# A change to a kernel

A Trainium2 kernel in Tile for eight cores. Each change is traced through the code before it is run; then its result is given, and at the end why.

## The inputs

From the reference program:

~~~python
kernel_name = 'mk_seq_preln_d1_jaxref_r8_125019'
_drawn_inputs = setup_float32
def setup_float32(seed: int=0):
    np.random.seed(seed)
    _w = jnp.asarray
    def _L0_attn_setup():
        import jax, jax.numpy as jnp
        import numpy as np
        B, S, HID = (1, 256, 512)
        NH, NKV = (32, 8)
        HD = HID // NH
        GROUPS = NH // NKV
        ROPE_THETA = 10000.0
        def _rope_cos_sin(seq_len, head_dim, dtype=jnp.float32):
            inv_freq = 1.0 / ROPE_THETA ** (jnp.arange(0, head_dim, 2, dtype=jnp.float32) / head_dim)
            t = jnp.arange(seq_len, dtype=jnp.float32)
            freqs = jnp.outer(t, inv_freq)
            emb = jnp.concatenate([freqs, freqs], axis=-1)
            return (jnp.cos(emb).astype(dtype), jnp.sin(emb).astype(dtype))
        def _rotate_half(x):
            x1, x2 = jnp.split(x, 2, axis=-1)
            return jnp.concatenate([-x2, x1], axis=-1)
        def _apply_rope(x, cos, sin):
            return x * cos[None, None] + _rotate_half(x) * sin[None, None]
        key = jax.random.key(0)
        k1, k2, k3, k4, k5 = jax.random.split(key, 5)
        return {'hidden_states': jax.random.normal(k1, (B, S, HID), jnp.float32), 'Wq': jax.random.normal(k2, (NH * HD, HID), jnp.float32) * 0.02, 'Wk': jax.random.normal(k3, (NKV * HD, HID), jnp.float32) * 0.02, 'Wv': jax.random.normal(k4, (NKV * HD, HID), jnp.float32) * 0.02, 'Wo': jax.random.normal(k5, (HID, NH * HD), jnp.float32) * 0.02}
    _L0_attn_in = _L0_attn_setup()
    def _L0_ffn_setup():
        import jax, jax.numpy as jnp
        import numpy as np
        HIDDEN = 512
        INTER = 1376
        key = jax.random.key(0)
        k0, k1, k2, k3 = jax.random.split(key, 4)
        scale_h = 1.0 / np.sqrt(HIDDEN)
        scale_i = 1.0 / np.sqrt(INTER)
        return {'x': jax.random.normal(k0, (4, 32, HIDDEN), dtype=jnp.float32), 'w_gate': jax.random.normal(k1, (INTER, HIDDEN), dtype=jnp.float32) * scale_h, 'w_up': jax.random.normal(k2, (INTER, HIDDEN), dtype=jnp.float32) * scale_h, 'w_down': jax.random.normal(k3, (HIDDEN, INTER), dtype=jnp.float32) * scale_i}
    _L0_ffn_in = _L0_ffn_setup()
    _d = {'L0_attn_hidden_states': _L0_attn_in['hidden_states'], 'L0_attn_Wq': _L0_attn_in['Wq'], 'L0_attn_Wk': _L0_attn_in['Wk'], 'L0_attn_Wv': _L0_attn_in['Wv'], 'L0_attn_Wo': _L0_attn_in['Wo'], 'L0_ffn_w_gate': _L0_ffn_in['w_gate'], 'L0_ffn_w_up': _L0_ffn_in['w_up'], 'L0_ffn_w_down': _L0_ffn_in['w_down']}
    _x0 = _d['L0_attn_hidden_states']
    _d['L0_attn_hidden_states'] = jax.random.normal(jax.random.fold_in(jax.random.key(0), 1), (2, 1024, 512), dtype=_x0.dtype)
    del _x0
    return _d
def setup_float32(seed=0):
    import zlib
    import numpy as np
    out = dict(_drawn_inputs(seed))
    spreads = {}
    factors = {'L0_attn_Wq': 8.0, 'L0_attn_Wk': 8.0, 'L0_attn_Wv': 2.691, 'L0_attn_Wo': 2.788}
    for name, (base, spread) in spreads.items():
        noise = np.random.default_rng([zlib.crc32(name.encode()), seed]).standard_normal(out[name].shape)
        drawn = base * np.exp(spread * noise) if base else spread * noise
        out[name] = jnp.asarray(drawn.astype(out[name].dtype))
    for name, factor in factors.items():
        out[name] = (out[name] * factor).astype(out[name].dtype)
    return out
def setup_inputs():
    return {k: jnp.asarray(v).astype(jnp.bfloat16) for k, v in setup_float32(0).items()}
~~~

## The kernel

This version passes the check below.

~~~python
from contextlib import ExitStack
import numpy as np
import ml_dtypes
from concourse import bass, mybir
from concourse.libnrt import PhysicalAddress, get_dma_mask_from_physical, logical_to_physical_core_id
F32 = mybir.dt.float32
BF = mybir.dt.bfloat16
FP = mybir.dt.float16
I32 = mybir.dt.int32
AF = mybir.ActivationFunctionType
OP = mybir.AluOpType
AX = mybir.AxisListType
NEG = -1.0e9
GUESS = 28.0
THRESH = 0.2495
GROUPS = [list(range(8))]
def input_shard_spec():
    return {"L0_attn_hidden_states": ("core_a", None, None)}
def _tables():
    inv = 1.0 / 10000.0 ** (np.arange(0, 16, 2, dtype=np.float32) / 16.0)
    t = np.arange(1024, dtype=np.float32)
    fr = np.outer(t, inv)
    cos = np.concatenate([np.cos(fr), np.cos(fr)], -1)
    sin = np.concatenate([-np.sin(fr), np.sin(fr)], -1)
    cs = np.stack([cos, sin], 1).astype(np.float16)
    kcs = np.ascontiguousarray(cs.reshape(8, 128, 2, 16).transpose(1, 2, 0, 3))
    qcs = np.ascontiguousarray(cs.reshape(2, 128, 4, 2, 16).transpose(2, 1, 3, 0, 4))
    v = np.arange(32)
    p = np.arange(128)
    L = np.zeros((4, 128, 128), np.float32)
    for i in range(4):
        m = (4 * v[:, None] + i < p[None]) & (p[None] <= 4 * v[:, None] + i + 4)
        L[i] = np.tile(np.where(m, NEG, 0.0), (4, 1))
    R = np.tile(np.where(v[:, None] >= v[None], 1.0, 0.0), (4, 1))
    tt = np.arange(128)
    kk = np.arange(512)
    M = np.stack([np.where(kk[None] <= 4 * tt[:, None] + i, 0.0, NEG) for i in range(4)])
    pos = 4 * tt[None] + np.arange(4)[:, None]
    sh = np.select([pos < 1, pos < 2, pos < 4, pos < 8, pos < 16, pos < 32], [0.0, 6.0, 11.0, 16.0, 20.0, 24.0], GUESS) / 8.0
    G = np.stack([sh, -sh], -1).astype(np.float32)
    bf = ml_dtypes.bfloat16
    return G, kcs, qcs, L.astype(bf), R.astype(bf), M.astype(bf), np.eye(128, dtype=np.float32)
def kernel(tc, ins, outs):
    nc = tc.nc
    x = ins["L0_attn_hidden_states"]
    wq, wk, wv, wo = (ins["L0_attn_W" + s] for s in "qkvo")
    wg, wu, wd = ins["L0_ffn_w_gate"], ins["L0_ffn_w_up"], ins["L0_ffn_w_down"]
    out = outs[0]
    pid = nc.partition_id()
    own = pid % 4
    G_h, kcs_h, qcs_h, L_h, R_h, M_h, eye = _tables()
    dram = lambda a, n: nc.inline_tensor(a, name=n)
    kcs_d, qcs_d = dram(kcs_h, "kcs_d"), dram(qcs_h, "qcs_d")
    G_d = dram(G_h, "G_d")
    L_d, R_d, M_d = dram(L_h, "L_d"), dram(R_h, "R_d"), dram(M_h, "M_d")
    eyef_d = dram(eye.astype(np.float16), "eyef_d")
    eyeb_d = dram(eye.astype(ml_dtypes.bfloat16), "eyeb_d")
    with ExitStack() as es:
        sb = es.enter_context(tc.sbuf_pool(name="sb", bufs=1))
        wk_ = es.enter_context(tc.sbuf_pool(name="wk", bufs=2))
        pp = es.enter_context(tc.sbuf_pool(name="pp", bufs=4))
        sps = es.enter_context(tc.psum_pool(name="sps", bufs=3))
        spo = es.enter_context(tc.psum_pool(name="spo", bufs=1))
        spm = es.enter_context(tc.psum_pool(name="spm", bufs=1))
        def wide(dt=F32):
            return sps.tile([128, 2, 512 if dt == F32 else 1024], dt, name="S", tag="S")
        def bank(shape, dt=F32, big=False):
            if big:
                return sps.tile(shape, dt, name="S", tag="S")
            return spm.tile(shape, dt, name="mp", tag="misc")
        xT = sb.tile([128, 4, 1024], BF, name="xT")
        wkvT = sb.tile([128, 4, 256], BF, name="wkvT")
        wqT = sb.tile([128, 4, 512], BF, name="wqT")
        woT = sb.tile([128, 4, 512], BF, name="woT")
        wgT = sb.tile([128, 4, 1376], BF, name="wgT")
        wuT = sb.tile([128, 4, 1376], BF, name="wuT")
        wdT = sb.tile([128, 11, 512], BF, name="wdT")
        xo = sb.tile([128, 2, 512], BF, name="xo")
        kcs = sb.tile([128, 2, 8, 16], FP, name="kcs")
        qcs = sb.tile([128, 2, 2, 16], FP, name="qcs")
        Lm = sb.tile([128, 128], BF, name="Lm")
        Rm = sb.tile([128, 32], BF, name="Rm")
        Mk = sb.tile([128, 512], BF, name="Mk")
        idf = sb.tile([128, 128], FP, name="idf")
        idb = sb.tile([128, 128], BF, name="idb")
        onesb = sb.tile([128, 128], BF, name="onesb")
        Gs = sb.tile([128, 2, 2], F32, name="Gs")
        mhalf = sb.tile([128, 4], F32, name="mhalf")
        x0 = x[0]
        xor = x0.rearrange("(c t four) h -> t c (four h)", c=2, four=4)[:, :, bass.ds(own * 512, 512)]
        nc.vector.memset(mhalf[:], -0.5)
        nc.vector.memset(Gs[:, 1, 0:1], GUESS / 8.0)
        nc.vector.memset(Gs[:, 1, 1:2], -GUESS / 8.0)
        hot = sb.tile([128, 512], BF, name="hot")
        junk = sb.tile([128, 4], F32, name="junk")
        nc.vector.memset(onesb[:], 1.0 / 512.0)
        nc.vector.memset(hot[:], 0.0)
        nc.sync.dma_start_transpose(wkvT[:, :, 0:128], wk[:, :])
        nc.sync.dma_start_transpose(wqT[:], wq[:, :])
        nc.sync.dma_start_transpose(xT[:, :, 0:512], x0[0:512, :])
        nc.sync.dma_start_transpose(wkvT[:, :, 128:256], wv[:, :])
        nc.sync.dma_start_transpose(xT[:, :, 512:1024], x0[512:1024, :])
        nc.sync.dma_start(Mk[:], M_d.rearrange("i t k -> t i k")[:, bass.ds(own, 1), :])
        nc.sync.dma_start(Lm[:], L_d.rearrange("i t k -> t i k")[:, bass.ds(own, 1), :])
        nc.sync.dma_start(Rm[:], R_d[:])
        nc.sync.dma_start(idb[:], eyeb_d[:])
        nc.sync.dma_start_transpose(woT[:], wo[:, :])
        nc.sync.dma_start_transpose(wgT[:], wg[:, :])
        nc.sync.dma_start_transpose(wuT[:], wu[:, :])
        nc.sync.dma_start_transpose(wdT[:, 0:10, :], wd[:, 0:1280])
        nc.sync.dma_start_transpose(wdT[:, 10:11, :], wd[:, 1248:1376])
        nc.scalar.dma_start(xo[:, 0:1, :], xor[:, 0:1, :])
        nc.gpsimd.dma_start(idf[:], eyef_d[:])
        nc.gpsimd.dma_start(qcs[:], qcs_d.rearrange("i t a c d -> t i (a c d)")[:, bass.ds(own, 1), :])
        nc.gpsimd.dma_start(kcs[:], kcs_d[:])
        nc.gpsimd.dma_start(xo[:, 1:2, :], xor[:, 1:2, :])
        nc.gpsimd.dma_start(Gs[:, 0:1, :], G_d.rearrange("i t k -> t i k")[:, bass.ds(own, 1), :])
        KT = [sb.tile([128, 2, 512], FP, name=f"KT{b}") for b in range(2)]
        V = [sb.tile([128, 4, 8, 32], BF, name=f"V{b}") for b in range(2)]
        ktok = [sb.tile([128, 4, 8, 32], FP, name=f"ktok{b}") for b in range(2)]
        qtok = [sb.tile([128, 32, 32], FP, name=f"qtok{c}") for c in range(2)]
        qsel = [sb.tile([128, 2, 4, 32], FP, name=f"qsel{c}") for c in range(2)]
        for b in range(2):
            nc.vector.memset(qtok[b][:, :, 16:32], 0.0)
            nc.vector.memset(qsel[b][:, :, :, 16:32], 0.0)
            nc.vector.memset(ktok[b][:, :, :, 17:32], 0.0)
            nc.vector.memset(ktok[b][:, :, :, 16:17], 32.0)
            nc.vector.memset(V[b][:, :, :, 17:32], 0.0)
            nc.vector.memset(V[b][:, :, :, 16:17], 1.0)
        class Stats:
            def __init__(self, n, name):
                self.n = n
                self.st = sb.tile([128, n, 6], F32, name=name + "_st")
                self.mv = sb.tile([128, n, 2], F32, name=name + "_mv")
                self.rs = sb.tile([128, n], F32, name=name + "_rs")
            def bn(self, k, src):
                nc.vector.bn_stats(self.st[:, k, :], src)
            def rstd(self):
                for k in range(self.n):
                    nc.vector.bn_aggr(self.mv[:, k, :], self.st[:, k, :])
                nc.vector.tensor_scalar(self.rs[:], self.mv[:, :, 1], 1e-5, None, OP.add)
                nc.gpsimd.tensor_tensor(self.rs[:], self.rs[:], mhalf[:, 0:self.n], OP.pow)
                return self
        wC = sb.tile([128, 4, 256], FP, name="wkvC")
        def centred(a, eng):
            cs = slice(128 * a, 128 * a + 128)
            mp = wide()
            for c in range(4):
                nc.tensor.matmul(mp[:, 0, 0:128], onesb[:], wkvT[:, c, cs], start=c == 0, stop=c == 3)
            yield
            mean = mp[:, 0, 0:128]
            if eng is nc.gpsimd:
                wm = sb.tile([128, 128], F32, name="wm")
                nc.scalar.copy(wm[:], mean)
                mean = wm[:]
            eng.tensor_tensor(wC[:, :, cs], wkvT[:, :, cs], mean.unsqueeze(1).to_broadcast([128, 4, 128]), OP.subtract)
        def kv_project(b, pv, a):
            cs = slice(128 * a, 128 * a + 128)
            for k in range(4):
                kt = 4 * b + k
                for c in range(4):
                    nc.tensor.matmul(pv[:, k, cs], xT[:, c, kt * 128:(kt + 1) * 128], wC[:, c, cs],
                                     start=c == 0 and k % 2 == 0 and a == 0, stop=c == 3, skip_group_check=True)
        kraws = [sb.tile([128, 4, 8, 16], FP, name=f"kraw{b}") for b in range(2)]
        kcss = [sb.tile([128, 2, 4, 16], FP, name=f"kcs{b}") for b in range(2)]
        def kv_rope(b, eng, lo, n):
            ks = slice(lo, lo + n)
            kraw = kraws[b]
            t1 = sb.tile([128, n, 8, 16], FP, name=f"kt1{b}{lo}")
            t2 = sb.tile([128, n, 8, 16], FP, name=f"kt2{b}{lo}")
            eng.tensor_tensor(t1[:], kraw[:, ks], kcss[b][:, 0, ks, :].unsqueeze(2).to_broadcast([128, n, 8, 16]), OP.mult)
            for d, s in ((slice(0, 8), slice(8, 16)), (slice(8, 16), slice(0, 8))):
                eng.tensor_tensor(t2[:, :, :, d], kraw[:, ks, :, s], kcss[b][:, 1, ks, d].unsqueeze(2).to_broadcast([128, n, 8, 8]), OP.mult)
            eng.tensor_tensor(ktok[b][:, ks, :, 0:16], t1[:], t2[:], OP.add)
        def k_transpose(b, tp):
            for h in range(2):
                for k in range(4):
                    nc.tensor.transpose(tp[:, h, k, :], ktok[b][:, k, 4 * h:4 * h + 4, :], idf[:])
        sq = [sb.tile([128, 4, 512], BF, name=f"xsq{b}") for b in range(2)]
        krs = [sb.tile([128, 4], F32, name=f"krs{b}") for b in range(2)]
        def square(b, c, eng):
            src = xT[:, c, 512 * b:512 * b + 512]
            if eng is nc.scalar:
                nc.scalar.activation(sq[b][:, c], src, AF.Square)
            else:
                eng.tensor_tensor(sq[b][:, c], src, src, OP.mult)
        def sums(b, a, st):
            for k in range(4):
                for c in range(4):
                    src = sq[b][:, c, k * 128:(k + 1) * 128] if a else xT[:, c, 512 * b + k * 128:512 * b + (k + 1) * 128]
                    nc.tensor.matmul(st[:, b, a, k:k + 1], src, onesb[:, 0:1], start=b == 0 and a == 0 and k == 0 and c == 0, stop=c == 3, skip_group_check=True)
        def krstd(b, st):
            m, rs = sb.tile([128, 4], F32, name=f"km{b}"), krs[b]
            nc.vector.tensor_copy(m[:], st[:, b, 0, :])
            yield
            nc.vector.tensor_tensor(m[:], m[:], m[:], OP.mult)
            yield
            nc.vector.scalar_tensor_tensor(rs[:], st[:, b, 1, :], 1e-5, m[:], OP.add, OP.subtract)
            nc.gpsimd.tensor_tensor(rs[:], rs[:], mhalf[:], OP.pow)
        def kscale(b, eng):
            eng.tensor_tensor(kcss[b][:], kcs[:, :, 4 * b:4 * b + 4, :], krs[b][:].unsqueeze(1).unsqueeze(3).to_broadcast([128, 2, 4, 16]), OP.mult)
        def v_out(b, pv):
            for k in range(4):
                nc.scalar.activation(V[b][:, k, :, 0:16], pv[:, k, 128:256].rearrange("p (g d) -> p g d", d=16), AF.Identity, scale=krs[b][:, k:k + 1])
        wq5 = wqT[:].rearrange("p k (h g j d) -> p k h j g d", h=2, g=4, j=4)
        def transpose4(src, dt, idt, name):
            tp = bank([128, 4, 128], dt)
            for k in range(4):
                nc.tensor.transpose(tp[:, k, :], src[:, k * 128:(k + 1) * 128], idt[:])
            t = wk_.tile([128, 4, 128], dt, name=name)
            nc.vector.tensor_copy(t[:], tp[:])
            yield
            return t
        def q_norm(c, st):
            xn = wk_.tile([128, 512], FP, name="xn")
            nc.vector.tensor_scalar(xn[:], xo[:, c, :], st.mv[:, 0, 0:1], st.rs[:, 0:1], OP.subtract, OP.mult)
            return xn
        def q_project(c, xnT):
            mp = bank([128, 32, 16], F32, True)
            for h in range(2):
                for k in range(4):
                    nc.tensor.matmul(mp[:, 16 * h:16 * h + 16, :].rearrange("p (j g) d -> p j g d", g=4), xnT[:, k, :], wq5[:, k, h],
                                     start=k == 0 and h == 0, stop=k == 3, skip_group_check=True)
            return mp
        def q_out(c, mp):
            qraw = wk_.tile([128, 32, 16], FP, name="qraw")
            sq = wk_.tile([128, 32, 16], F32, name="sq")
            nc.scalar.copy(qraw[:], mp[:])
            nc.scalar.activation(sq[:], mp[:], AF.Square)
            return qraw, sq
        def q_rope(c, qraw):
            q = qtok[c]
            t1 = wk_.tile([128, 32, 16], FP, name="qo1")
            t2 = wk_.tile([128, 32, 16], FP, name="qo2")
            nc.vector.tensor_tensor(t1[:], qraw[:], qcs[:, 0, c, :].unsqueeze(1).to_broadcast([128, 32, 16]), OP.mult)
            yield
            for d, s in ((slice(0, 8), slice(8, 16)), (slice(8, 16), slice(0, 8))):
                nc.vector.tensor_tensor(t2[:, :, d], qraw[:, :, s], qcs[:, 1, c, d].unsqueeze(1).to_broadcast([128, 32, 8]), OP.mult)
                yield
            nc.vector.tensor_tensor(q[:, :, 0:16], t1[:], t2[:], OP.add)
        def q_back(c, sq):
            q, big = qtok[c], c == 0
            n2 = wk_.tile([128, 32], F32, name="n2")
            top = wk_.tile([128, 1], F32, name="top")
            sel = wk_.tile([128, 32], F32, name="sel")
            qs = wk_.tile([128, 2, 4, 64], FP, name="qs")
            nc.vector.tensor_reduce(n2[:], sq[:], AX.X, OP.add)
            nc.vector.tensor_reduce(top[:], n2[:], AX.X, OP.max)
            yield
            nc.vector.scalar_tensor_tensor(qs[:].rearrange("p h j (g d) -> p (h j g) d", d=16), n2[:].unsqueeze(2).to_broadcast([128, 32, 16]), top[:],
                                           q[:, :, 0:16], OP.is_ge, OP.mult)
            nc.vector.tensor_tensor(qs[:, :, 0:2], qs[:, :, 0:2], qs[:, :, 2:4], OP.add)
            nc.vector.tensor_tensor(qsel[c][:, :, :, 0:16], qs[:, :, 0].rearrange("p h (g d) -> p h g d", d=16),
                                    qs[:, :, 1].rearrange("p h (g d) -> p h g d", d=16), OP.add)
            nc.vector.tensor_scalar(sel[:], n2[:], top[:], None, OP.is_ge)
            yield
            tp = bank([128, 2, 128], FP)
            for h in range(2):
                nc.tensor.transpose(tp[:, h, :], qsel[c][:, h], idf[:])
            pass
            qsT = wk_.tile([128, 2, 128], FP, name="qsT")
            nc.vector.tensor_copy(qsT[:], tp[:])
            yield
            mx = wk_.tile([128, 2], F32, name="smx")
            for kb in range(c + 1):
                if kb:
                    yield
                S = bank([128, 512], F32)
                for h in range(2):
                    nc.tensor.matmul(S[:], qsT[:, h, :], KT[kb][:, h, :], start=h == 0, stop=h == 1)
                if kb == c:
                    tr = wk_.tile([128, 512], BF, name="trash")
                    nc.vector.tensor_tensor_reduce(tr[:], S[:], Mk[:], 1.0, NEG * 4, OP.add, OP.max, mx[:, kb:kb + 1])
                else:
                    nc.vector.tensor_reduce(mx[:, kb:kb + 1], S[:], AX.X, OP.max)
            if c == 1:
                nc.vector.tensor_tensor(mx[:, 0:1], mx[:, 0:1], mx[:, 1:2], OP.max)
            nc.vector.tensor_scalar(mx[:, 0:1], mx[:, 0:1], -1.0 / 32.0, Gs[:, c, 0:1], OP.mult, OP.add)
            nc.vector.tensor_scalar(q[:, :, 16], sel[:], mx[:, 0:1], Gs[:, c, 1:2], OP.mult, OP.add)
            yield
            return (yield from q_transpose(c, False))
        def q_transpose(c, big):
            q = qtok[c]
            QT = wk_.tile([128, 2, 4, 128], FP, name="QT")
            tp = bank([128, 2, 4, 128], FP, big)
            for h in range(2):
                for j in range(4):
                    nc.tensor.transpose(tp[:, h, j, :], q[:, 16 * h + 4 * j:16 * h + 4 * j + 4, :], idf[:])
            for h in range(2):
                nc.vector.tensor_copy(QT[:, h], tp[:, h])
            yield
            return QT
        fl = sb.tile([128, 2, 2, 4, 4], F32, name="fl")
        def flag():
            mn = sb.tile([128, 1], BF, name="flm")
            bad = sb.tile([1, 1], I32, name="flb")
            nc.vector.tensor_reduce(mn[:], fl[:].rearrange("p c h j g -> p (c h j g)"), AX.X, OP.min)
            yield
            mp = bank([1, 1], F32, True)
            nc.tensor.matmul(mp[:], mn[:], onesb[:, 0:1], start=True, stop=True)
            nc.vector.tensor_scalar(bad[:], mp[:], THRESH, None, OP.is_lt)
            return nc.values_load(bad[0:1, 0:1], min_val=0, max_val=1)
        def true_max(c):
            q = qtok[c]
            nc.vector.memset(q[:, :, 16:17], 0.0)
            QT = run(q_transpose(c, True))
            ml = sb.tile([128, c + 1, 32], F32, name=f"ml{c}")
            for hd in range(32):
                h, j, gg = hd // 16, hd // 4 % 4, hd % 4
                r = slice(32 * gg, 32 * gg + 32)
                for kb in range(c + 1):
                    S = bank([128, 512], F32, True)
                    nc.tensor.matmul(S[:], QT[r, h, j, :], KT[kb][r, h, :], start=True, stop=True, tile_position=(32 * gg, 0), skip_group_check=True)
                    tr = wk_.tile([128, 512], BF, name="trash")
                    if kb == c:
                        nc.vector.tensor_tensor_reduce(tr[:], S[:], Mk[:], 1.0, NEG * 4, OP.add, OP.max, ml[:, kb, hd:hd + 1])
                    else:
                        nc.vector.tensor_reduce(ml[:, kb, hd:hd + 1], S[:], AX.X, OP.max)
            if c == 1:
                nc.vector.tensor_tensor(ml[:, 0, :], ml[:, 0, :], ml[:, 1, :], OP.max)
            nc.vector.tensor_scalar(q[:, :, 16], ml[:, 0, :], -1.0 / 32.0, None, OP.mult)
            return run(q_transpose(c, True))
        class Attention:
            def __init__(self, c, QT, checked=True):
                self.c, self.QT, self.checked = c, QT, checked
                self.A = wk_.tile([128, 32, 16], FP, name="A")
                self.P = {}
                self.rounds = [(h, kt) for h in range(2) for kt in range(4 * c + 4)]
            def W(self, kt):
                return 128 - max(0, 32 * (kt - 4 * self.c))
            def scores(self, h, kt, warm=False):
                W, QT = self.W(kt), self.QT
                diag = kt >= 4 * self.c
                S2 = [wide() for _ in range(2)]
                if warm:
                    nc.tensor.matmul(S2[0][:, 0, :], onesb[:], hot[:], start=True, stop=True, skip_group_check=True)
                for m in range(2 if diag else 1):
                    for gg in range(4):
                        r = slice(32 * gg, 32 * gg + 32)
                        Sv = S2[gg // 2][:, gg % 2, 0:4 * W].rearrange("p (j w) -> p j w", w=W)
                        if m == 0:
                            nc.tensor.matmul(Sv, KT[kt // 4][r, h, (kt % 4) * 128:(kt % 4 + 1) * 128], QT[r, h, :, 128 - W:128],
                                             start=True, stop=not diag, tile_position=(32 * gg, 0), skip_group_check=True)
                        else:
                            nc.tensor.matmul(Sv[:, :, 0:32], Lm[r, :], Rm[r, :].unsqueeze(1).to_broadcast([32, 4, 32]),
                                             start=False, stop=True, tile_position=(32 * gg, 0), skip_group_check=True)
                P = pp.tile([128, 4, 512], BF, name="P")
                self.P[h, kt] = P
                for gp in range(2):
                    nc.scalar.activation(P[:, 2 * gp:2 * gp + 2, 0:4 * W], S2[gp][:, :, 0:4 * W], AF.Exp, scale=0.25)
            def values(self, h, kt):
                W = self.W(kt)
                if kt == 0:
                    self.O = spo.tile([128, 4, 128], F32, name="O")
                P = self.P.pop((h, kt))
                last = kt == 4 * self.c + 3
                for gg in range(4):
                    nc.tensor.matmul(self.O[32 * gg:32 * gg + 32, :, 128 - W:128], V[kt // 4][:, kt % 4, 4 * h + gg, :],
                                     P[:, gg, 0:4 * W].rearrange("p (j w) -> p j w", w=W),
                                     start=kt == 0, stop=last, tile_position=(0, 32 * gg), skip_group_check=True)
                if last:
                    self.Os = wk_.tile([128, 4, 128], BF, name="Os")
                    nc.vector.tensor_copy(self.Os[:], self.O[:])
                    return self.normalise(h, self.Os, self.checked)
            def normalise(self, h, Os, checked=True):
                tp = bank([128, 4, 4, 32], BF)
                for j in range(4):
                    nc.tensor.transpose(tp[:, j, :, :], Os[:, j, :], idb[:])
                pass
                rl = wk_.tile([128, 4, 4], F32, name="rl")
                nc.vector.reciprocal(rl[:], tp[:, :, :, 16])
                if checked:
                    t = wk_.tile([128, 4, 4], F32, name="rlc")
                    nc.gpsimd.tensor_scalar(t[:], rl[:], 1.0e26, None, OP.is_le)
                    nc.gpsimd.tensor_scalar(fl[:, self.c, h], rl[:], 1.0e-30, None, OP.is_ge)
                    nc.gpsimd.tensor_tensor(fl[:, self.c, h], fl[:, self.c, h], t[:], OP.mult)
                nc.vector.tensor_tensor(self.A[:, 16 * h:16 * h + 16, :].rearrange("p (g j) d -> p j g d", j=4),
                                        tp[:, :, :, 0:16], rl[:].unsqueeze(3).to_broadcast([128, 4, 4, 16]), OP.mult)
                yield
        ys = [Stats(1, f"sy{c}") for c in range(2)]
        def rest(c, A, yo, tail):
            y = sb.tile([128, 512], F32, name=f"y{c}")
            yn = sb.tile([128, 512], FP, name=f"yn{c}")
            yield from rest_a(c, A, y, yn, tail)
            yield
            yield from rest_b(c, y, yn, yo, tail)
        def rest_a(c, A, y, yn, tail):
            AT = yield from transpose4(A[:].rearrange("p h d -> p (h d)"), FP, idf, "AT")
            mp = bank([128, 512], F32, tail)
            if tail:
                nc.tensor.matmul(mp[:], idb[:], xo[:, c, :], start=True, stop=False)
            for k in range(4):
                nc.tensor.matmul(mp[:], AT[:, k, :], woT[:, k, :], start=k == 0 and not tail, stop=k == 3)
            st = ys[c]
            if tail:
                yield
                st.bn(0, mp[:])
                nc.scalar.copy(y[:], mp[:])
            else:
                nc.vector.tensor_tensor(y[:], mp[:], xo[:, c, :], OP.add)
                st.bn(0, y[:])
            mv, rs = st.rstd().mv, st.rs
            nc.vector.tensor_scalar(yn[:], y[:], mv[:, 0, 0:1], rs[:, 0:1], OP.subtract, OP.mult)
            yield
        def rest_b(c, y, yn, yo, tail):
            ynT = yield from transpose4(yn, FP, idf, "ynT")
            hT = wk_.tile([128, 11, 128], BF, name="hT")
            if not tail:
                nc.vector.memset(wdT[0:32, 10, :], 0.0)
            def gate_up(t0, n):
                busy[0] = True
                if tail:
                    S = wide()
                    gp, up = (S[:, i, 0:n * 128].rearrange("p (m t) -> p m t", t=128) for i in range(2))
                else:
                    S = bank([128, 4, 128])
                    gp, up = S[:, 0:n], S[:, 2:2 + n]
                for w, ps in ((wgT, gp), (wuT, up)):
                    for m in range(n):
                        s = 1248 if t0 + m == 10 else (t0 + m) * 128
                        for k in range(4):
                            nc.tensor.matmul(ps[:, m, :], w[:, k, s:s + 128], ynT[:, k, :],
                                             start=k == 0 and m == 0 and (tail or w is wgT), stop=k == 3, skip_group_check=True)
                return n, gp, up
            def act(t0, n, gp, up):
                th = wk_.tile([128, 4, 128], BF, name="th")
                nc.scalar.activation(th[:, 0:n, :], gp, AF.Tanh, scale=0.5 if tail else 1.0)
                if tail:
                    a = wk_.tile([128, 4, 128], BF, name="sgb")
                    u = wk_.tile([128, 4, 128], BF, name="sgu")
                    nc.scalar.activation(u[:, 0:n, :], up, AF.Copy, scale=0.5)
                    nc.vector.scalar_tensor_tensor(a[:, 0:n, :], th[:, 0:n, :], 1.0, gp, OP.add, OP.mult)
                    nc.vector.tensor_tensor(hT[:, t0:t0 + n, :], a[:, 0:n, :], u[:, 0:n, :], OP.mult)
                else:
                    a = wk_.tile([128, 4, 128], BF, name="sgb")
                    nc.vector.scalar_tensor_tensor(a[:, 0:n, :], th[:, 0:n, :], 1.0, gp, OP.add, OP.mult)
                    nc.vector.tensor_tensor(hT[:, t0:t0 + n, :], a[:, 0:n, :], up, OP.mult)
            if tail:
                parts = [(t0, gate_up(t0, n)) for t0, n in ((0, 4), (4, 4), (8, 2), (10, 1))]
                for t0, p in parts:
                    act(t0, *p)
                for h in range(2):
                    mp = bank([128, 256], F32, h == 1)
                    hs = slice(256 * h, 256 * h + 256)
                    for m in range(11):
                        nc.tensor.matmul(mp[:], hT[:, m, :], wdT[:, m, hs], start=m == 0, stop=m == 10)
                    nc.vector.tensor_tensor(yo[c][:, hs], mp[:], y[:, hs], OP.add)
                    yield
                return
            else:
                last = None
                for t0 in range(0, 11, 2):
                    n, gp, up = gate_up(t0, min(2, 11 - t0))
                    gu = wk_.tile([128, 2, 2, 128], BF, name="gu")
                    nc.vector.tensor_scalar(gu[:, 0, 0:n], gp, 0.5, None, OP.mult)
                    nc.vector.tensor_copy(gu[:, 1, 0:n], up)
                    if last:
                        act(*last)
                    last = (t0, n, gu[:, 0, 0:n], gu[:, 1, 0:n])
                    yield
                act(*last)
                yield
            mp = bank([128, 512], F32, True)
            for m in range(11):
                nc.tensor.matmul(mp[:], hT[:, m, :], wdT[:, m, :], start=m == 0, stop=m == 10)
                if m % 3 == 2 or m == 10:
                    yield
            nc.vector.tensor_tensor(yo[c][:], mp[:], y[:], OP.add)
        yo = [sb.tile([128, 512], BF, name=f"yo{c}") for c in range(2)]
        rc = [sb.tile([128, 8, 512], BF, name=f"rc{c}") for c in range(2)]
        def send(cc, c, hs, k):
            dv = out.rearrange("b (c t i) h -> c t b i h", c=2, i=4)[c]
            for arm in tc.SwitchCoreId([mybir.EngineType.Pool, mybir.EngineType.SP], n=128):
                base = arm.logical - arm.logical % 8
                me = arm.logical % 8
                phys = [logical_to_physical_core_id(base + r, 0, trn_type="TRN2") for r in range(8)]
                masks = [get_dma_mask_from_physical(phys[r], phys[0]) for r in range(8)]
                if me:
                    pa = PhysicalAddress.from_phys(phys[0])
                    cc.remote_dma(rc[c][:, me, hs], yo[c][:, hs], remote_sem=cc.sems[k], pid=pa.pnc, routing_id=pa.rid, dma_engine_mask=masks[me])
                else:
                    cc.wait_entry_barrier(synchronizes=[rc[c][:, :, hs]])
                    nc.sync.dma_start(out=dv[:, 0, 0, hs], in_=yo[c][:, hs])
                    cc.wait_inc(cc.sems[k], sum(bin(masks[r]).count("1") for r in range(1, 8)), acquire=[rc[c][:, :, hs]])
                    nc.sync.dma_start(out=dv[:, 0, 1:4, hs], in_=rc[c][:, 1:4, hs])
                    nc.sync.dma_start(out=dv[:, 1, :, hs], in_=rc[c][:, 4:8, hs])
        def run(g):
            while True:
                try:
                    next(g)
                except StopIteration as e:
                    return e.value
        class Filler:
            def __init__(self):
                self.q, self.out, self.urgent, self.held = [], {}, [], None
            def add(self, key, g):
                self.q.append((key, g))
            def step(self):
                if not self.q and not self.urgent:
                    return False
                if self.urgent and not self.held:
                    self.q.insert(0, (None, self.urgent.pop(0)))
                key, g = self.q[0]
                try:
                    self.held = next(g)
                except StopIteration as e:
                    self.out[key] = e.value
                    self.q.pop(0)
                    self.held = None
                return True
            def drain(self):
                while self.step():
                    pass
        ENG = {mybir.EngineType.PE, mybir.EngineType.Activation, mybir.EngineType.DVE, mybir.EngineType.Pool}
        def heat(n):
            warm = spo.tile([128, 512], F32, name="O")
            for _ in range(n):
                nc.tensor.matmul(warm[:], onesb[:], hot[:], start=True, stop=True, skip_group_check=True)
        sx0, sx1 = Stats(1, "sx0"), Stats(1, "sx1")
        def side1(qb):
            tp = bank([128, 2, 4, 128], FP)
            k_transpose(1, tp)
            nc.vector.tensor_copy(KT[1][:], tp[:].rearrange("p h k t -> p h (k t)"))
            yield
            return (yield from qb)
        es.enter_context(tc.manual_schedule(engines=ENG))
        if True:
            heat(8)
            nc.scalar.activation(junk[:], mhalf[:], AF.Exp)
            sx0.bn(0, xo[:, 0, :])
            sx0.rstd()
            w = centred(0, nc.vector)
            next(w)
            run(w)
            xn0 = q_norm(0, sx0)
            heat(2)
            xnT0 = run(transpose4(xn0, FP, idf, "xnT"))
            heat(1)
            mp0 = q_project(0, xnT0)
            sx1.bn(0, xo[:, 1, :])
            sx1.rstd()
            qraw0, sq0 = q_out(0, mp0)
            xn1 = q_norm(1, sx1)
            for c in range(3):
                square(0, c, nc.vector)
            square(0, 3, nc.scalar)
            heat(2)
            pv0 = wide()[:].rearrange("p a (b n) -> p (a b) n", n=256)
            kv_project(0, pv0, 0)
            nc.scalar.copy(kraws[0][:].rearrange("p k g d -> p k (g d)"), pv0[:, :, 0:128])
            st = spo.tile([128, 2, 2, 4], F32, name="O")
            sums(0, 0, st)
            sums(0, 1, st)
            w = centred(1, nc.gpsimd)
            next(w)
            tp1 = bank([128, 4, 128], FP)
            for k in range(4):
                nc.tensor.transpose(tp1[:, k, :], xn1[:, k * 128:(k + 1) * 128], idf[:])
            run(w)
            xnT1 = wk_.tile([128, 4, 128], FP, name="xnT")
            nc.scalar.copy(xnT1[:], tp1[:])
            qr, ks = q_rope(0, qraw0), krstd(0, st)
            next(qr)
            next(ks)
            next(qr)
            next(ks)
            next(qr)
            run(ks)
            run(qr)
            pv1 = wide()[:].rearrange("p a (b n) -> p (a b) n", n=256)
            kv_project(1, pv1, 0)
            sums(1, 0, st)
            kv_project(0, pv0, 1)
            for c in range(4):
                square(1, c, nc.scalar)
            nc.scalar.copy(kraws[1][:].rearrange("p k g d -> p k (g d)"), pv1[:, :, 0:128])
            qb = q_back(0, sq0)
            next(qb)
            kscale(0, nc.vector)
            kv_rope(0, nc.gpsimd, 0, 1)
            kv_rope(0, nc.vector, 1, 3)
            next(qb)
            v_out(0, pv0)
            sums(1, 1, st)
            mp1 = q_project(1, xnT1)
            ks = krstd(1, st)
            next(ks)
            next(ks)
            run(ks)
            kscale(1, nc.gpsimd)
            kv_rope(1, nc.gpsimd, 0, 4)
            tp = sps.tile([128, 2, 4, 128], FP, name="S", tag="S")
            k_transpose(0, tp)
            qraw1, sq1 = q_out(1, mp1)
            nc.scalar.copy(KT[0][:, 0], tp[:, 0].rearrange("p k t -> p (k t)"))
            nc.vector.tensor_copy(KT[0][:, 1], tp[:, 1].rearrange("p k t -> p (k t)"))
            next(qb)
            qr = q_rope(1, qraw1)
            next(qr)
            next(qr)
            next(qb)
            kv_project(1, pv1, 1)
            run(qr)
            QT0 = run(qb)
            v_out(1, pv1)
            qb1 = q_back(1, sq1)
            next(qb1)
            next(qb1)
        fill = Filler()
        busy = [False]
        lag = []
        def values():
            att, h, kt = lag.pop(0)
            return att.values(h, kt)
        def attend(att, fill):
            for h, kt in att.rounds:
                att.scores(h, kt, att.c == 1 and not busy[0])
                busy[0] = False
                lag.append((att, h, kt))
                g = values() if len(lag) > 2 else None
                fill.step()
                if g is not None:
                    fill.urgent.append(g)
        att0 = Attention(0, QT0)
        fill.add("QT1", side1(qb1))
        attend(att0, fill)
        while "QT1" not in fill.out:
            fill.step()
        with ExitStack() as es2:
            if True:
                nc.vector.memset(rc[0][0:1, 0, 0:1], 0.0)
                cc = es2.enter_context(tc.collective(replica_groups=GROUPS, shared_outs=[rc[0][:], rc[1][:]], sems=3))
                att1 = Attention(1, fill.out["QT1"])
                def side0():
                    yield
                    yield
                    yield from rest(0, att0.A, yo, False)
                fill.add("r0", side0())
                attend(att1, fill)
                while lag:
                    g1 = values()
                fill.step()
                run(g1)
                fill.step()
                y = sb.tile([128, 512], F32, name="y1")
                yn = sb.tile([128, 512], FP, name="yn1")
                ra = rest_a(1, att1.A, y, yn, True)
                ld = flag()
                next(ld)
                next(ra)
                tc.mark_branch_hint_location("slow", hint="LikelyTaken")
                bad = run(ld)
                next(ra)
                fill.step()
                heat(8)
                run(ra)
                fill.drain()
                with tc.If(bad, preferred_fallthrough_block=True, label="slow"):
                    for c in range(2):
                        att = Attention(c, true_max(c), False)
                        for rd in att.rounds:
                            att.scores(*rd)
                            g = att.values(*rd)
                            if g is not None:
                                run(g)
                        if c == 0:
                            run(rest(0, att.A, yo, False))
                        else:
                            run(rest_a(1, att.A, y, yn, False))
                rb = rest_b(1, y, yn, yo, True)
                next(rb)
                send(cc, 0, slice(0, 512), 0)
                next(rb)
                send(cc, 1, slice(0, 256), 1)
                run(rb)
                send(cc, 1, slice(256, 512), 2)
~~~

## The check

Each version is built for the chip and then run in the instruction-level simulator with its race detector on. The run must end, and the outputs must be finite and agree with the reference within bounds. A version can fail by a data race, a semaphore race, a deadlock, NaN or inf, wrong values, a read of memory that it has not written, or a refusal by the build. The simulator fills memory that was never written with NaN and refuses most reads of bytes that still belong to an earlier tile. Tile gives a tile its slot at its first write; tiles of one tag take their slots in the order in which the code first writes them, while other ready work may be reordered; a deadlock over slots is found when the kernel is built.

## Change 1, to the kernel above

~~~diff
--- before.py
+++ after.py
@@ -153,14 +153,15 @@
                 wm = sb.tile([128, 128], F32, name="wm")
                 nc.scalar.copy(wm[:], mean)
                 mean = wm[:]
+                yield
             eng.tensor_tensor(wC[:, :, cs], wkvT[:, :, cs], mean.unsqueeze(1).to_broadcast([128, 4, 128]), OP.subtract)
-        def kv_project(b, pv, a):
+        def kv_project(b, pv, a, tiles=range(4)):
             cs = slice(128 * a, 128 * a + 128)
-            for k in range(4):
+            for k in tiles:
                 kt = 4 * b + k
                 for c in range(4):
                     nc.tensor.matmul(pv[:, k, cs], xT[:, c, kt * 128:(kt + 1) * 128], wC[:, c, cs],
-                                     start=c == 0 and k % 2 == 0 and a == 0, stop=c == 3, skip_group_check=True)
+                                     start=c == 0 and k % 2 == 0 and (a == 0 or b == 1), stop=c == 3, skip_group_check=True)
         kraws = [sb.tile([128, 4, 8, 16], FP, name=f"kraw{b}") for b in range(2)]
         kcss = [sb.tile([128, 2, 4, 16], FP, name=f"kcs{b}") for b in range(2)]
         def kv_rope(b, eng, lo, n):
@@ -203,12 +204,12 @@
             for k in range(4):
                 nc.scalar.activation(V[b][:, k, :, 0:16], pv[:, k, 128:256].rearrange("p (g d) -> p g d", d=16), AF.Identity, scale=krs[b][:, k:k + 1])
         wq5 = wqT[:].rearrange("p k (h g j d) -> p k h j g d", h=2, g=4, j=4)
-        def transpose4(src, dt, idt, name):
+        def transpose4(src, dt, idt, name, eng=None):
             tp = bank([128, 4, 128], dt)
             for k in range(4):
                 nc.tensor.transpose(tp[:, k, :], src[:, k * 128:(k + 1) * 128], idt[:])
             t = wk_.tile([128, 4, 128], dt, name=name)
-            nc.vector.tensor_copy(t[:], tp[:])
+            (eng or nc.vector.tensor_copy)(t[:], tp[:])
             yield
             return t
         def q_norm(c, st):
@@ -222,11 +223,12 @@
                     nc.tensor.matmul(mp[:, 16 * h:16 * h + 16, :].rearrange("p (j g) d -> p j g d", g=4), xnT[:, k, :], wq5[:, k, h],
                                      start=k == 0 and h == 0, stop=k == 3, skip_group_check=True)
             return mp
-        def q_out(c, mp):
+        def q_out(c, mp, both=True):
             qraw = wk_.tile([128, 32, 16], FP, name="qraw")
             sq = wk_.tile([128, 32, 16], F32, name="sq")
             nc.scalar.copy(qraw[:], mp[:])
-            nc.scalar.activation(sq[:], mp[:], AF.Square)
+            if both:
+                nc.scalar.activation(sq[:], mp[:], AF.Square)
             return qraw, sq
         def q_rope(c, qraw):
             q = qtok[c]
@@ -299,6 +301,7 @@
             mp = bank([1, 1], F32, True)
             nc.tensor.matmul(mp[:], mn[:], onesb[:, 0:1], start=True, stop=True)
             nc.vector.tensor_scalar(bad[:], mp[:], THRESH, None, OP.is_lt)
+            yield
             return nc.values_load(bad[0:1, 0:1], min_val=0, max_val=1)
         def true_max(c):
             q = qtok[c]
@@ -328,11 +331,11 @@
                 self.rounds = [(h, kt) for h in range(2) for kt in range(4 * c + 4)]
             def W(self, kt):
                 return 128 - max(0, 32 * (kt - 4 * self.c))
-            def scores(self, h, kt, warm=False):
+            def scores(self, h, kt, warm=0):
                 W, QT = self.W(kt), self.QT
                 diag = kt >= 4 * self.c
                 S2 = [wide() for _ in range(2)]
-                if warm:
+                for _ in range(warm):
                     nc.tensor.matmul(S2[0][:, 0, :], onesb[:], hot[:], start=True, stop=True, skip_group_check=True)
                 for m in range(2 if diag else 1):
                     for gg in range(4):
@@ -360,7 +363,10 @@
                                      start=kt == 0, stop=last, tile_position=(0, 32 * gg), skip_group_check=True)
                 if last:
                     self.Os = wk_.tile([128, 4, 128], BF, name="Os")
-                    nc.vector.tensor_copy(self.Os[:], self.O[:])
+                    if self.c == 1 and h == 1:
+                        nc.scalar.copy(self.Os[:], self.O[:])
+                    else:
+                        nc.vector.tensor_copy(self.Os[:], self.O[:])
                     return self.normalise(h, self.Os, self.checked)
             def normalise(self, h, Os, checked=True):
                 tp = bank([128, 4, 4, 32], BF)
@@ -383,6 +389,8 @@
             yn = sb.tile([128, 512], FP, name=f"yn{c}")
             yield from rest_a(c, A, y, yn, tail)
             yield
+            if not tail:
+                yield
             yield from rest_b(c, y, yn, yo, tail)
         def rest_a(c, A, y, yn, tail):
             AT = yield from transpose4(A[:].rearrange("p h d -> p (h d)"), FP, idf, "AT")
@@ -396,14 +404,18 @@
                 yield
                 st.bn(0, mp[:])
                 nc.scalar.copy(y[:], mp[:])
+                st.rstd()
+                yield
             else:
                 nc.vector.tensor_tensor(y[:], mp[:], xo[:, c, :], OP.add)
                 st.bn(0, y[:])
-            mv, rs = st.rstd().mv, st.rs
+            if not tail:
+                st.rstd()
+            mv, rs = st.mv, st.rs
             nc.vector.tensor_scalar(yn[:], y[:], mv[:, 0, 0:1], rs[:, 0:1], OP.subtract, OP.mult)
             yield
         def rest_b(c, y, yn, yo, tail):
-            ynT = yield from transpose4(yn, FP, idf, "ynT")
+            ynT = yield from transpose4(yn, FP, idf, "ynT", nc.scalar.copy if tail else None)
             hT = wk_.tile([128, 11, 128], BF, name="hT")
             if not tail:
                 nc.vector.memset(wdT[0:32, 10, :], 0.0)
@@ -463,7 +475,7 @@
             mp = bank([128, 512], F32, True)
             for m in range(11):
                 nc.tensor.matmul(mp[:], hT[:, m, :], wdT[:, m, :], start=m == 0, stop=m == 10)
-                if m % 3 == 2 or m == 10:
+                if m in (3, 6, 8, 10):
                     yield
             nc.vector.tensor_tensor(yo[c][:], mp[:], y[:], OP.add)
         yo = [sb.tile([128, 512], BF, name=f"yo{c}") for c in range(2)]
@@ -512,12 +524,16 @@
                 while self.step():
                     pass
         ENG = {mybir.EngineType.PE, mybir.EngineType.Activation, mybir.EngineType.DVE, mybir.EngineType.Pool}
-        def heat(n):
-            warm = spo.tile([128, 512], F32, name="O")
+        def heat(n, big=False):
+            warm = bank([128, 512], F32, True) if big else spo.tile([128, 512], F32, name="O")
             for _ in range(n):
                 nc.tensor.matmul(warm[:], onesb[:], hot[:], start=True, stop=True, skip_group_check=True)
         sx0, sx1 = Stats(1, "sx0"), Stats(1, "sx1")
         def side1(qb):
+            next(qb)
+            yield
+            next(qb)
+            yield
             tp = bank([128, 2, 4, 128], FP)
             k_transpose(1, tp)
             nc.vector.tensor_copy(KT[1][:], tp[:].rearrange("p h k t -> p h (k t)"))
@@ -556,7 +572,7 @@
             tp1 = bank([128, 4, 128], FP)
             for k in range(4):
                 nc.tensor.transpose(tp1[:, k, :], xn1[:, k * 128:(k + 1) * 128], idf[:])
-            run(w)
+            wm = next(w)
             xnT1 = wk_.tile([128, 4, 128], FP, name="xnT")
             nc.scalar.copy(xnT1[:], tp1[:])
             qr, ks = q_rope(0, qraw0), krstd(0, st)
@@ -567,39 +583,43 @@
             next(qr)
             run(ks)
             run(qr)
+            run(w)
             pv1 = wide()[:].rearrange("p a (b n) -> p (a b) n", n=256)
             kv_project(1, pv1, 0)
             sums(1, 0, st)
-            kv_project(0, pv0, 1)
+            mp1 = q_project(1, xnT1)
             for c in range(4):
                 square(1, c, nc.scalar)
             nc.scalar.copy(kraws[1][:].rearrange("p k g d -> p k (g d)"), pv1[:, :, 0:128])
             qb = q_back(0, sq0)
             next(qb)
             kscale(0, nc.vector)
-            kv_rope(0, nc.gpsimd, 0, 1)
-            kv_rope(0, nc.vector, 1, 3)
+            kv_rope(0, nc.vector, 0, 4)
             next(qb)
+            qraw1, sq1 = q_out(1, mp1, False)
+            tp = sps.tile([128, 2, 4, 128], FP, name="S", tag="S")
+            k_transpose(0, tp)
+            nc.scalar.copy(KT[0][:, 0], tp[:, 0].rearrange("p k t -> p (k t)"))
+            nc.vector.tensor_copy(KT[0][:, 1], tp[:, 1].rearrange("p k t -> p (k t)"))
+            nc.scalar.activation(sq1[:], mp1[:], AF.Square)
+            kv_project(0, pv0, 1, (0, 1))
+            next(qb)
+            kv_project(0, pv0, 1, (2, 3))
             v_out(0, pv0)
+            qr = q_rope(1, qraw1)
+            next(qr)
+            next(qr)
+            next(qb)
             sums(1, 1, st)
-            mp1 = q_project(1, xnT1)
+            pv1 = wide()[:].rearrange("p a (b n) -> p (a b) n", n=256)
+            kv_project(1, pv1, 1)
             ks = krstd(1, st)
             next(ks)
+            next(qr)
             next(ks)
             run(ks)
             kscale(1, nc.gpsimd)
             kv_rope(1, nc.gpsimd, 0, 4)
-            tp = sps.tile([128, 2, 4, 128], FP, name="S", tag="S")
-            k_transpose(0, tp)
-            qraw1, sq1 = q_out(1, mp1)
-            nc.scalar.copy(KT[0][:, 0], tp[:, 0].rearrange("p k t -> p (k t)"))
-            nc.vector.tensor_copy(KT[0][:, 1], tp[:, 1].rearrange("p k t -> p (k t)"))
-            next(qb)
-            qr = q_rope(1, qraw1)
-            next(qr)
-            next(qr)
-            next(qb)
-            kv_project(1, pv1, 1)
             run(qr)
             QT0 = run(qb)
             v_out(1, pv1)
@@ -614,7 +634,7 @@
             return att.values(h, kt)
         def attend(att, fill):
             for h, kt in att.rounds:
-                att.scores(h, kt, att.c == 1 and not busy[0])
+                att.scores(h, kt, 0 if busy[0] else 2 if att.c else 1)
                 busy[0] = False
                 lag.append((att, h, kt))
                 g = values() if len(lag) > 2 else None
@@ -639,6 +659,7 @@
                 attend(att1, fill)
                 while lag:
                     g1 = values()
+                heat(1, True)
                 fill.step()
                 run(g1)
                 fill.step()
@@ -649,12 +670,15 @@
                 next(ld)
                 next(ra)
                 tc.mark_branch_hint_location("slow", hint="LikelyTaken")
-                bad = run(ld)
+                next(ld)
+                fill.step()
                 next(ra)
                 fill.step()
-                heat(8)
+                bad = run(ld)
+                heat(8, True)
+                next(ra)
+                fill.drain()
                 run(ra)
-                fill.drain()
                 with tc.If(bad, preferred_fallthrough_block=True, label="slow"):
                     for c in range(2):
                         att = Attention(c, true_max(c), False)
~~~

### Trace

1. Hunks in order.
 - `centred`: a `yield` after the `wm` copy, gpsimd form only.
 - `kv_project`: a `tiles` argument; `start` now also true for `b == 1`.
 - `transpose4`: optional copy engine. `q_out`: Square optional.
 - `flag`: a `yield` before `values_load`.
 - `scores`: `warm` is a count.
 - `values`: ACT copies `Os` for c=1, h=1.
 - `rest`: one more yield when not tail. `rest_a`: tail yields after `rstd`. `rest_b`: ynT copy on ACT in the tail, and yields at m = 3, 6, 8, 10.
 - `heat`: may use tag "S". `side1`: two `next(qb)` first.
 - Prologue: reordered, with a second `pv1`. `attend`: warm 0/1/2. Tail: reordered.

2. `centred(1, nc.gpsimd)`. Trips: `next(w)` emits the matmuls; `wm = next(w)` emits the ACT copy of the mean; `run(w)` emits the Pool subtract. The inner `wm` is that function's local, so the outer name does not touch it. The Pool operands are `wkvT` and SBUF `wm`, with no PSUM, which GpSimd could not read. First reader of `wC[:, :, 128:256]`: `kv_project(0, pv0, 1, (0, 1))`, well after `run(w)`. `centred(0, nc.vector)` has one yield, and `next` then `run` covers it.

3. Accumulation bits. One `pv` tile is 4x256 fp32 = 4 KiB = 2 banks, with k=0,1 in one bank and k=2,3 in the other.
 - `pv0`, a=0: start at k=0 and k=2, c=0, clears each bank. a=1 never starts; columns 128:256 have clear bits, so c=0 overwrites and c=1..3 add. Splitting into (0, 1) and (2, 3) alters nothing there.
 - Second `pv1`, a=1: would the new slot carry old bits? `(a == 0 or b == 1)` gives start at k=0 and k=2; k=1 and k=3 find clear bits. The Trainium skill's PSUM page states this bank-wide clearing and the overwrite where a bit is clear. `v_out(1, pv1)` reads only 128:256, all written by a=1; columns 0:128 were read from the first `pv1` into `kraws[1]`.

4. Tag "S" in the prologue, 3 slots. First writes in order: centred mp (T1), mp0 (T2), pv0 (T3), centred mp (T4), pv1 (T5), mp1 (T6), tp (T7), new pv1 (T8).
 - T4 needs T1: read by the wC subtract, earlier.
 - T5 needs T2: both `q_out(0)` reads are earlier.
 - T6 needs T4: its only reader, the `wm` copy, is earlier.
 - T7 needs a slot while pv0 and mp1 live: T5's last reader, the `kraws[1]` copy, is earlier.
 - T8 needs one of T3, T6, T7: `v_out(0, pv0)`, the Square of `mp1` and both KT[0] copies are all earlier.
 No slot wait points at a later line.

5. q_back(0) by segment. next 1: n2, top. next 2: qs, qsel, sel, after `run(qr)` filled `qtok[0]`. next 3: the misc tp and qsT. next 4: S from `KT[0]`, after both KT[0] copies. `run(qb)`: QT0. `ktok[0]` comes from `kv_rope(0, nc.vector, 0, 4)`, before `k_transpose(0, tp)`. Its scratch is kt100 and kt200 at n=4, in place of n=1 plus n=3: same bytes.
 Second `q_rope(1)`: three `next`, then `run`, matching its three yields and the final add. `sq1` is first written by the separate Square, before `q_back(1, sq1)`. `xnT1` is copied before `q_project(1, xnT1)`.
 `krstd(1)` reads `st[:, 1, 1]` only after `sums(1, 1, st)`; `st` is the only live "O" tile.

6. `side1`. `qb1` has had two `next`. Its first `next(qb)` makes qsT; the second runs kb=0 on KT[0] and stops at `if kb: yield`. Does kb=1 read KT[1] too early? No: `k_transpose` and the KT[1] copy come next, then `yield from qb` runs kb=1. Each misc tile is read within its own segment, so an urgent `normalise` cannot find one held.
 Steps in `attend(att0)`: rounds 0-4 yield, round 5 returns QT1; att0's h=0 normalise takes rounds 6 and 7.

7. `scores` with warm 1 or 2: a full `start=True` write into S2[0] bank 0, then gg=0's `start=True` write over columns 0:4W. Exp reads only 0:4W. The mask pass with `start=False` follows. `range(0)` serves the slow path.

8. Filler r0, numbered steps: 1-2 idle, 3 AT, 4 y/yn, 5-6 idle (6 is new), 7 ynT, 8-13 gate_up, 14 act, 15-18 wd matmuls holding one "S" tile M, 19 the add. In `attend(att1)`, urgent work takes rounds 2, 3, 10, 11, so 12 r0 steps run. Step 3 falls in round 4, after att0's last normalise in round 2.
 m = 3, 6, 8, 10 still gives four yields.

9. Tail. `heat(1, True)` takes an S slot with no M yet. Step 13, `run(g1)`, step 14. `next(ld)`: minimum over `fl`, after `g1` wrote its last part. `next(ra)`: AT. `next(ld)`: flag mp, read into `bad`. Step 15 allocates M; `next(ra)` allocates ra's mp; step 16; `run(ld)` loads `bad`; `heat(8, True)` needs a third slot. Live: M and ra's mp; the flag mp's reader is already emitted. It fits.
 `next(ra)`: bn, y, rstd. `fill.drain()`: steps 17-19, without allocation, write `yo[0]`. `run(ra)`: yn. ra's three tail yields before its last are met by three `next`. The values load on PE waits for a DVE write whose matmul precedes it, so no cycle forms.

10. Could `rest_b`'s four `gate_up` tiles over 3 slots deadlock? That code is unaltered: the fourth waits for act 0 on ACT and DVE, which depends only on the first `gate_up` and on earlier work. The ynT ACT copy precedes the tanh on ACT and needs only transposes.

11. ACT copies: `Os` goes fp32 PSUM to bf16 SBUF, ynT goes fp16 PSUM to fp16 SBUF. Reads at any dtype are legal for ScalarE. `st.mv` and `st.rs` are written by `rstd()` on both paths before yn. No new SBUF tiles.

12. No fault found. The riskiest new access is the second `pv1`, holding only a=1; `start=c == 0 and k % 2 == 0 and (a == 0 or b == 1)` closes it, and the slot order in step 4 frees its banks. Next is `heat(8, True)` beside M and ra's mp, closed by `bad` reading the flag tile earlier. The forecast is a pass, with residual doubt over builder behaviour around the values load.

Verdict before the run: it passes the check (chance of passing: 90 in 100).

### Result

The version passed the check.

## Why change 1 passed

A near version deadlocked:

~~~text
concourse.bass_interp.DeadlockException: Deadlock detected!
Tile S_418 (needed by I-419, InstMatmult from kernel.py::179) is waiting for a slot of tag 'S' (without tag= or offset=, a tile's tag is its name) of pool 'sps' (bufs=3); all of that tag's slots are held by S_274, S_351, S_384.
If the tiles on a line above must be live at the same time, raise bufs= for their tag or give some of them another tag.
Core 0, ins I-420, InstMatmult from kernel.py::179 deadlocked waiting for instruction I-419, InstMatmult from kernel.py::179 to start in instruction I-420
[cut]
~~~

From that version to this one:

~~~diff
--- before.py
+++ after.py
@@ -162,5 +162,5 @@
                 for c in range(4):
                     nc.tensor.matmul(pv[:, k, cs], xT[:, c, kt * 128:(kt + 1) * 128], wC[:, c, cs],
-                                     start=c == 0 and k % 2 == 0 and a == 0, stop=c == 3, skip_group_check=True)
+                                     start=c == 0 and k % 2 == 0 and (a == 0 or b == 1), stop=c == 3, skip_group_check=True)
         kraws = [sb.tile([128, 4, 8, 16], FP, name=f"kraw{b}") for b in range(2)]
         kcss = [sb.tile([128, 2, 4, 16], FP, name=f"kcs{b}") for b in range(2)]
@@ -612,4 +612,5 @@
             next(qb)
             sums(1, 1, st)
+            pv1 = wide()[:].rearrange("p a (b n) -> p (a b) n", n=256)
             kv_project(1, pv1, 1)
             ks = krstd(1, st)
~~~

The tightest place is `tp` in the prologue. Tag "S" has three slots, and the change moves `k_transpose(0, tp)` ahead of the second half of `pv0`.

The near version kept one `pv1` for both halves. When `tp` is first written, the live tiles are `pv0`, `pv1` and `mp1`, likely S_274, S_351 and S_384; the waiting S_418 is `tp`. None can be freed. `kv_project(0, pv0, 1, (0, 1))` and `kv_project(1, pv1, 1)` follow the transposes on PE. `nc.scalar.activation(sq1[:], mp1[:], AF.Square)` follows, on ACT, the `KT[0][:, 0]` copy that reads `tp`. The wait closes on itself; the message states the slot rule, the code the order.

The added `pv1 = wide()...` ends the first tile at the `kraws[1]` copy, so `tp` takes its slot. The new tile comes after `v_out(0, pv0)`, the Square and both KT[0] copies, so a slot comes free without a cycle.

A new slot carries old bits, and its a=1 matmuls would otherwise never start a group. `(a == 0 or b == 1)` supplies the start at k=0 and k=2; by the Trainium skill's PSUM page that clears the whole bank, so k=1 and k=3 overwrite.

In the kernel before the change, `v_out(0, pv0)` stood before `tp`, so `pv0` was already free.

On a chip. No chip run of this version is shown, and a pass in the simulator leaves that open.

The trace in hindsight. The forecast was right. Step 4 decided it, by freeing T5 at the `kraws[1]` copy before `tp` needs a slot and by placing the new `pv1` after the last readers of `pv0`, `mp1` and `tp`; step 3 closed the bits of that tile. 

Recounts agree: two banks per `pv` tile, 12 steps of r0 in the 16 rounds of `attend(att1)`, 19 steps in all, and four tail yields in `rest_a`. The pass settles the doubt of step 12 about the values load, and step 10 on `gate_up`, for the build and the simulator. The slow branch's result under the new yields is not shown by any printed run.

To carry over. When work on a long-lived PSUM tile is moved across the first write of another tile of its tag, list the live tiles and check that one slot's last reader does not sit behind the waiting write. When a tile is split in two to free a slot, check that the second one's first matmul in each bank carries `start`.
